# Re-timing of the background projection, transpose and output work across the steps of each tile in a raw-Bass GRU kernel, with the accompanying waits and epilogue

A Trainium2 kernel in raw Bass, reviewed for correctness before it was run.

## The reference

~~~python
import numpy as np
import jax
import jax.numpy as jnp
def _softmax(x, axis=-1):
    return jax.nn.softmax(x, axis=axis)
def _gelu(x):
    return jax.nn.gelu(x, approximate=True)
def _silu(x):
    return jax.nn.silu(x)
def _sigmoid(x):
    return jax.nn.sigmoid(x)
def _layernorm(x, axis=-1, eps=1e-05):
    m = jnp.mean(x, axis=axis, keepdims=True)
    v = jnp.var(x, axis=axis, keepdims=True)
    return (x - m) / jnp.sqrt(v + eps)
def _scatter_add(tgt, idx, src, axis=0):
    return tgt.at[idx].add(src)
def _segment_sum(src, seg, n):
    return jax.ops.segment_sum(src, seg, n)
kernel_name = 'mk_cond_resid_d1_seqx_r2_73e926'
def setup_inputs(seed: int=0):
    np.random.seed(seed)
    _w = jnp.asarray
    def _rec_inputs():
        import jax
        import jax.numpy as jnp
        _rk = jax.random.key(seed)
        x = 0.0001044 + 1 * jax.random.normal(jax.random.fold_in(_rk, 1), (16, 512, 512), jnp.float32)
        _lenS = 512 - jax.random.randint(jax.random.fold_in(_rk, 7), (16,), 0, max(1, 512 // 4) + 1, jnp.int32)
        _lenS2 = 512 - jax.random.randint(jax.random.fold_in(_rk, 8), (16,), 0, max(1, 512 // 4) + 1, jnp.int32)
        cond_1024 = 0.00141218 + 0.997886 * jax.random.normal(jax.random.fold_in(_rk, 11), (16, 512), jnp.float32)
        return (x, cond_1024)
    x, cond_1024 = _rec_inputs()
    def _L0_cond_setup():
        import jax, jax.numpy as jnp
        import numpy as np
        B, T, C = (64, 256, 512)
        key = jax.random.key(seed)
        ks = jax.random.split(key, 17)
        s_in = 1.0 / np.sqrt(C)
        def lin(kw, kb, fan_in):
            s = 1.0 / np.sqrt(fan_in)
            W = jax.random.uniform(kw, (C, fan_in), jnp.float32, -s, s)
            b = jax.random.uniform(kb, (C,), jnp.float32, -s, s)
            return (W, b)
        Wxz, bxz = lin(ks[0], ks[1], C)
        Whz, bhz = lin(ks[2], ks[3], C)
        Wxr, bxr = lin(ks[4], ks[5], C)
        Whr, bhr = lin(ks[6], ks[7], C)
        Wxh, bxh = lin(ks[8], ks[9], C)
        Whh, bhh = lin(ks[10], ks[11], C)
        Whq, bhq = lin(ks[12], ks[13], C)
        X = jax.random.normal(ks[14], (B, T, C), jnp.float32)
        h0 = jax.random.normal(ks[15], (B, C), jnp.float32)
        return {'X': X, 'h0': h0, 'Wxz': Wxz, 'bxz': bxz, 'Whz': Whz, 'bhz': bhz, 'Wxr': Wxr, 'bxr': bxr, 'Whr': Whr, 'bhr': bhr, 'Wxh': Wxh, 'bxh': bxh, 'Whh': Whh, 'bhh': bhh, 'Whq': Whq, 'bhq': bhq}
    _L0_cond_all = _L0_cond_setup()
    _L0_cond_in = {k: v for k, v in _L0_cond_all.items() if k in ('Wxz', 'bxz', 'Whz', 'bhz', 'Wxr', 'bxr', 'Whr', 'bhr', 'Wxh', 'bxh', 'Whh', 'bhh', 'Whq', 'bhq')}
    del _L0_cond_all
    return {'x': x, 'cond_1024': cond_1024, 'L0_cond_Wxz': _L0_cond_in['Wxz'], 'L0_cond_bxz': _L0_cond_in['bxz'], 'L0_cond_Whz': _L0_cond_in['Whz'], 'L0_cond_bhz': _L0_cond_in['bhz'], 'L0_cond_Wxr': _L0_cond_in['Wxr'], 'L0_cond_bxr': _L0_cond_in['bxr'], 'L0_cond_Whr': _L0_cond_in['Whr'], 'L0_cond_bhr': _L0_cond_in['bhr'], 'L0_cond_Wxh': _L0_cond_in['Wxh'], 'L0_cond_bxh': _L0_cond_in['bxh'], 'L0_cond_Whh': _L0_cond_in['Whh'], 'L0_cond_bhh': _L0_cond_in['bhh'], 'L0_cond_Whq': _L0_cond_in['Whq'], 'L0_cond_bhq': _L0_cond_in['bhq']}
def reference(x, cond_1024, L0_cond_Wxz, L0_cond_bxz, L0_cond_Whz, L0_cond_bhz, L0_cond_Wxr, L0_cond_bxr, L0_cond_Whr, L0_cond_bhr, L0_cond_Wxh, L0_cond_bxh, L0_cond_Whh, L0_cond_bhh, L0_cond_Whq, L0_cond_bhq):
    import jax
    import jax.numpy as jnp
    def _L0_cond_ref(X, h0, Wxz, bxz, Whz, bhz, Wxr, bxr, Whr, bhr, Wxh, bxh, Whh, bhh, Whq, bhq):
        import jax, jax.numpy as jnp
        import numpy as np
        B, T, C = (64, 256, 512)
        Xz = jnp.einsum('btc,hc->tbh', X, Wxz) + bxz
        Xr = jnp.einsum('btc,hc->tbh', X, Wxr) + bxr
        Xh = jnp.einsum('btc,hc->tbh', X, Wxh) + bxh
        def step(H, xs):
            xz, xr, xh = xs
            Z = jax.nn.sigmoid(xz + H @ Whz.T + bhz)
            R = jax.nn.sigmoid(xr + H @ Whr.T + bhr)
            H_tilda = jnp.tanh(xh + R * H @ Whh.T + bhh)
            H_new = Z * H + (1.0 - Z) * H_tilda
            Y = H_new @ Whq.T + bhq
            return (H_new, Y)
        _, Ys = jax.lax.scan(step, h0, (Xz, Xr, Xh))
        return jnp.transpose(Ys, (1, 0, 2))
    x = x + _L0_cond_ref(x, cond_1024, L0_cond_Wxz, L0_cond_bxz, L0_cond_Whz, L0_cond_bhz, L0_cond_Wxr, L0_cond_bxr, L0_cond_Whr, L0_cond_bhr, L0_cond_Wxh, L0_cond_bxh, L0_cond_Whh, L0_cond_bhh, L0_cond_Whq, L0_cond_bhq)
    return x
_drawn_inputs = setup_inputs
def setup_inputs(seed=0):
    import zlib
    import numpy as np
    out = dict(_drawn_inputs(seed))
    spreads = {}
    factors = {'cond_1024': 3.353,
     'L0_cond_bxz': 22.801,
     'L0_cond_Whz': 4.098,
     'L0_cond_bhz': 24.378,
     'L0_cond_Wxr': 8.0,
     'L0_cond_bxr': 200.0,
     'L0_cond_Whr': 8.0,
     'L0_cond_bhr': 200.0,
     'L0_cond_bxh': 4.701,
     'L0_cond_bhh': 4.614}
    for name, (base, spread) in spreads.items():
        noise = np.random.default_rng([zlib.crc32(name.encode()), seed]).standard_normal(out[name].shape)
        drawn = base * np.exp(spread * noise) if base else spread * noise
        out[name] = jnp.asarray(drawn.astype(out[name].dtype))
    for name, factor in factors.items():
        out[name] = (out[name] * factor).astype(out[name].dtype)
    return out
~~~

## The kernel before

This version passed the check below.

~~~python
from contextlib import ExitStack
import concourse.bass as bass
from concourse import mybir
F32 = mybir.dt.float32
F32R = mybir.dt.float32r
BF16 = mybir.dt.bfloat16
ALU = mybir.AluOpType
ACT = mybir.ActivationFunctionType
P = 128
G = 4
Q = 32
B = 16
TS = P // B
UNROLL = 2
R_PARTS = [(0, 1), (1, 4)]
S_PARTS = [(0, 1), (1, 4)]
NR, NS = len(R_PARTS), len(S_PARTS)
HI, LO = range(2)
R, Z, H = range(3)
RT, ZT, Y, T = range(3, 7)
JOB_BANK = {R: 0, Z: 1, RT: 2, H: 3, ZT: 0, Y: 1, T: 2}
INJECT = "inject"
PROJECT = ([(HI, w, m) for m in range(G) for w in (HI, LO)] + [(LO, HI, m) for m in range(G)])
UNITS = {job: PROJECT for job in (R, Z, H, Y)} | {job: list(range(G)) for job in (RT, ZT, T)}
BACKGROUND = [
    ([(R, 0, 1)], [(R, 1, 7)]),
    ([(R, 7, 8)], [INJECT, (R, 8, 12), (Z, 0, 1)]),
    ([(Z, 1, 2)], [(Z, 2, 8)]),
    ([(Z, 8, 9)], [INJECT, (RT, 0, 4), (Z, 9, 12)]),
    ([(H, 0, 1)], [(H, 1, 8)]),
    ([(H, 8, 9)], [INJECT, (H, 9, 12), (ZT, 0, 4)]),
    ([(Y, 0, 1)], [(Y, 1, 8)]),
    ([(Y, 8, 9)], [INJECT, (Y, 9, 12), (T, 0, 4)]),
]
SCALAR_JOBS = {0: ["x_hi"], 1: ["states_hi"], 4: [RT], 6: [ZT]}
VECTOR_JOBS = {0: [Y], 1: ["x_lo"], 2: [R], 3: ["residual"], 4: [Z], 5: ["states_lo"], 6: [H]}
def gru(nc, x, h0, w_x, b_x, w_h, b_h, w_q, b_q, out):
    batch, steps, chans = x.shape
    assert batch == B and chans == G * P
    tiles = steps // TS
    turns = tiles // UNROLL
    with ExitStack() as ctx:
        def sb(name, shape, dt=F32):
            return ctx.enter_context(nc.sbuf_tensor(name, shape, dt))
        def bank(name):
            return ctx.enter_context(nc.psum_tensor(name, [P, 512], F32))
        def sem(name):
            return ctx.enter_context(nc.semaphore(name))
        mats = [*w_x, w_q, *w_h]
        n_split = 4
        w_raw = sb("w_raw", [P, len(mats), G, chans])
        w_split = [sb(f"w_split{a}", [P, n_split, G, chans], F32R) for a in (HI, LO)]
        w_gate = sb("w_gate", [P, 3, G, chans])
        ident = sb("ident", [P, P])
        bias_raw = sb("bias_raw", [P, 3, chans])
        bias_gate = sb("bias_gate", [P, 3, chans])
        bias_out = sb("bias_out", [P, chans])
        pick = sb("pick", [P, TS // 2, Q])
        x_in = sb("x_in", [P, 2, chans])
        x_rows = sb("x_rows", [P, 3, chans])
        y_out = sb("y_out", [P, 2, chans])
        x_part = [sb(f"x_part{a}", [P, G, P], F32R) for a in (HI, LO)]
        states = sb("states", [P, 2, G, B, TS])
        states_part = [sb(f"states_part{a}", [P, G, P], F32R) for a in (HI, LO)]
        x_gate = sb("x_gate", [P, 2, 2, TS, G, B])
        h0_in = sb("h0_in", [P, P])
        state = sb("state", [P, G, B])
        reset_state = sb("reset_state", [P, G, Q])
        pre_t = [sb(f"pre_t{g}", [P, G, Q]) for g in range(3)]
        pre_sum = [sb(f"pre_sum{g}", [P, G, B]) for g in range(2)]
        r_gate = sb("r_gate", [P, G, B])
        z_gate = sb("z_gate", [P, G, B])
        z_not = sb("z_not", [P, G, B])
        cand = sb("cand", [P, G, B])
        kept = sb("kept", [P, G, B])
        fresh = sb("fresh", [P, G, B])
        pre = [bank(f"pre{g}") for g in range(2)]
        pre_h = [bank(f"pre_h{n}") for n in range(2)]
        job_bank = [bank(f"job{n}") for n in range(4)]
        banks = [*pre, *pre_h, *job_bank]
        zeroed = sem("zeroed")
        ident_ready = sem("ident_ready")
        w_loaded = [sem(f"w_loaded{m}") for m in range(len(mats))]
        bias_loaded = sem("bias_loaded")
        bias_ready = sem("bias_ready")
        pick_ready = sem("pick_ready")
        zeros_ready = sem("zeros_ready")
        h0_loaded = sem("h0_loaded")
        h0_turned = sem("h0_turned")
        w_turned = sem("w_turned")
        w_hi_ready = sem("w_hi_ready")
        bank_free = [sem(f"bank_free{n}") for n in range(8)]
        x_loaded = [sem("x_loaded0"), sem("x_loaded1")]
        names = ("xr", "xz", "xh", "xr_t", "xz_t", "y", "x_t")
        job_done = [sem(f"done_{n}") for n in names]
        job_copied = [sem(f"copied_{n}") for n in names]
        x_hi_ready = sem("x_hi_ready")
        states_hi_ready = sem("states_hi_ready")
        states_lo_ready = sem("states_lo_ready")
        residual_put = sem("residual_put")
        pre_done = [sem("r_pre_done"), sem("z_pre_done"), sem("h_pre_done")]
        pre_turned = [sem("r_pre_turned"), sem("z_pre_turned"), sem("h_pre_turned")]
        pre_summed = [sem("r_pre_summed"), sem("z_pre_summed")]
        r_ready = sem("r_ready")
        z_ready = sem("z_ready")
        z_not_ready = sem("z_not_ready")
        cand_ready = sem("cand_ready")
        reset_ready = sem("reset_ready")
        kept_ready = sem("kept_ready")
        fresh_ready = sem("fresh_ready")
        state_ready = sem("state_ready")
        state_kept = sem("state_kept")
        stored = [sem("stored0"), sem("stored1")]
        block = ctx.enter_context(nc.Block())
        def by_block(t):
            if t.shape[-1] == P:
                return t.rearrange("p (i m) -> p m i", m=G)
            return t.rearrange("p (j i m) -> p j m i", j=G, m=G)
        def ordered(for_gate, to, of):
            return (to.rearrange("p (j m i) -> p j m i", j=G, m=G), by_block(of)) if for_gate else (to, of)
        def turnable(t, m):
            return t.rearrange("p (c m) -> p m c", m=G)[:, m, :]
        x_v = x.rearrange("b (n t) c -> n b t c", t=TS)
        out_v = out.rearrange("b (n t) c -> n b t c", t=TS)
        def tile_loop(eng, tile):
            for par in range(UNROLL):
                tile(0, par, first=True, last=False)
            with eng.Fori(1, turns - 1) as i:
                for par in range(UNROLL):
                    tile(i, par, first=False, last=False)
            for par in range(UNROLL):
                tile(turns - 1, par, first=False, last=True)
        @block.sync
        def _(sp):
            def load(n, par):
                sp.dma_start(x_in[:, par, :], x_v[n]).then_inc(x_loaded[par], 16)
            def store(n, par):
                sp.dma_start(out_v[n], y_out[:, par, :]).then_inc(stored[par], 16)
            def tile(i, par, first, last):
                n = i * UNROLL + par
                if not first:
                    sp.wait_ge(job_copied[Y], n - 1)
                    store(n - 2, par)
                if not last:
                    sp.wait_ge(residual_put, n + 1)
                    load(n + 2, par)
            sp.wait_ge(zeroed, 1)
            for par in range(2):
                load(par, par)
            for j in range(G):
                sp.dma_start(h0_in[Q * j:Q * j + B, :], h0[:, P * j:P * (j + 1)]).then_inc(h0_loaded, 16)
            for a, b in enumerate((b_x, b_h)):
                for g in range(3):
                    sp.dma_start((bias_gate if a == 0 else bias_raw)[:, g, :],
                                 b[g].rearrange("(a n) -> a n", a=1).to_broadcast([P, chans])
                                 ).then_inc(bias_loaded, 16)
            sp.dma_start(bias_out[:], b_q.rearrange("(a n) -> a n", a=1).to_broadcast([P, chans])
                         ).then_inc(bias_loaded, 16)
            tile_loop(sp, tile)
            for par in range(2):
                sp.wait_ge(job_copied[Y], tiles - 1 + par)
                store(tiles - 2 + par, par)
            for par in range(2):
                sp.wait_ge(stored[par], tiles // 2 * 16)
        @block.gpsimd
        def _(pool):
            nc.gpsimd.memset(h0_in[:], 0.0).then_inc(zeroed, 1)
            nc.gpsimd.memset(ident[:], 0.0).then_inc(ident_ready, 1)
            pool.wait_ge(ident_ready, 1)
            nc.gpsimd.affine_select(out=ident[:], in_=ident[:], compare_op=ALU.not_equal, fill=1.0,
                                    base=0, pattern=[[-1, P]], channel_multiplier=1
                                    ).then_inc(ident_ready, 1)
            pool.wait_ge(ident_ready, 2)
            rows = ident[:].rearrange("p (b q s) -> p q s b", b=B, s=2)
            for q in range(TS // 2):
                nc.gpsimd.tensor_copy(pick[:, q, :].rearrange("p (s b) -> p s b", s=2), rows[:, q]
                                      ).then_inc(pick_ready, 1)
        @block.tensor
        def _(pe):
            def unit(job, k, par):
                to = job_bank[JOB_BANK[job]]
                u = UNITS[job][k]
                if job == T:
                    mm = nc.tensor.transpose(to[:, P * u:P * (u + 1)], turnable(x_in[:, par, :], u), ident[:])
                elif job in (RT, ZT):
                    mm = nc.tensor.transpose(to[:, P * u:P * (u + 1)], turnable(x_rows[:, job - RT, :], u),
                                             ident[:])
                else:
                    a, w, m = u
                    of = states_part if job == Y else x_part
                    mat = 3 if job == Y else job
                    mm = nc.tensor.matmul(to[:], of[a][:, m, :], w_split[w][:, mat, m, :],
                                          start=(k == 0), stop=(k == len(UNITS[job]) - 1))
                if k == len(UNITS[job]) - 1:
                    mm.then_inc(job_done[job], 1)
            def wait_for(job, k, n, i, par, first, last):
                if job in (R, Z, H) and k == 0:
                    pe.wait_ge(x_hi_ready, n + 2)
                    if job == R:
                        pe.wait_ge(job_copied[ZT], n + 1)
                    elif job == H:
                        pe.wait_ge(job_copied[H], n + 1)
                    elif not first:
                        pe.wait_ge(job_copied[Y], n - 1)
                elif job in (R, Z, H) and UNITS[job][k] == (LO, HI, 0):
                    pe.wait_ge(job_copied[T], n + 2)
                elif job in (RT, ZT) and k == 0:
                    pe.wait_ge(job_copied[job - RT], n + 2)
                    pe.wait_ge(job_copied[T if job == RT else R], n + 2)
                elif job == Y and k == 0:
                    if last and par == 1:
                        pe.wait_ge(job_copied[Y], n - 1)
                    else:
                        pe.wait_ge(job_copied[Z], n + 2)
                    pe.wait_ge(states_hi_ready, n)
                elif job == Y and UNITS[job][k] == (LO, HI, 0):
                    pe.wait_ge(states_lo_ready, n)
                elif job == T and k == 0:
                    pe.wait_ge(x_loaded[par], (i + 2) * 16)
                    pe.wait_ge(job_copied[RT], n + 2)
            def inject(par, q, buf):
                for j in range(G):
                    nc.tensor.matmul(pre_h[buf][Q * j:Q * (j + 1), 0:P], pick[:, q, :],
                                     x_rows[:, H, P * j:P * (j + 1)], start=True, stop=False,
                                     skip_group_check=True)
            def recur(g, t):
                for m in range(G):
                    for h, (a, _) in enumerate(S_PARTS):
                        if m == a and g == R:
                            pe.wait_ge(state_ready, t * NS + h + 1)
                    for j in range(G):
                        mm = nc.tensor.matmul(pre[g][Q * j:Q * j + B, 0:P], state[:, m, :],
                                              w_gate[:, g, m, P * j:P * (j + 1)], start=(m == 0),
                                              stop=(m == G - 1))
                mm.then_inc(pre_done[g], 1)
            def recur_h(t, s, buf):
                for m in range(G):
                    for h, (a, _) in enumerate(R_PARTS):
                        if m == a:
                            pe.wait_ge(reset_ready, t * NR + h + 1)
                    st = reset_state[:, m, B:Q] if s == 0 else reset_state[:, m, :]
                    for j in range(G):
                        mm = nc.tensor.matmul(pre_h[buf][Q * j:Q * j + st.shape[-1], 0:P], st,
                                              w_gate[:, H, m, P * j:P * (j + 1)], start=False,
                                              stop=(m == G - 1), skip_group_check=True)
                mm.then_inc(pre_done[H], 1)
            def background(units, n, i, par, step, first, last):
                for unit_run in units:
                    if unit_run == INJECT:
                        q = (step // 2 + 1) % (TS // 2)
                        if q == 0 and last and par == 1:
                            continue
                        if q == 0:
                            pe.wait_ge(job_copied[H], n + 2)
                        inject(par, q, (step // 2 + 1) % 2)
                        continue
                    job, a, b = unit_run
                    if job == Y and first and par == 0:
                        continue
                    if job == T and last or job not in (Y, T) and last and par == 1:
                        continue
                    for k in range(a, b):
                        wait_for(job, k, n, i, par, first, last)
                        unit(job, k, par)
            def tile(i, par, first, last):
                n = i * UNROLL + par
                for step in range(TS):
                    t = n * TS + step
                    recur(R, t)
                    recur(Z, t)
                    background(BACKGROUND[step][0], n, i, par, step, first, last)
                    recur_h(t, step % 2, step // 2 % 2)
                    background(BACKGROUND[step][1], n, i, par, step, first, last)
            pe.wait_ge(ident_ready, 2)
            for n in range(len(mats) * G):
                mat, m = divmod(n, G)
                if m == 0:
                    pe.wait_ge(w_loaded[mat], 16)
                if n >= 8:
                    pe.wait_ge(bank_free[n % 8], n // 8)
                for j in range(G):
                    mm = nc.tensor.transpose(banks[n % 8][:, P * j:P * (j + 1)],
                                             turnable(w_raw[:, mat, j, :], m), ident[:])
                mm.then_inc(w_turned, 1)
            for n in range(8):
                pe.wait_ge(bank_free[n], (len(mats) * G - 1 - n) // 8 + 1)
            pe.wait_ge(pick_ready, TS // 2)
            pe.wait_ge(zeros_ready, 1)
            for par in range(2):
                pe.wait_ge(x_loaded[par], 16)
                if par == 1:
                    pe.wait_ge(job_copied[RT], 1)
                for k in range(G):
                    unit(T, k, par)
                if par == 0:
                    pe.wait_ge(x_hi_ready, 1)
                    pe.wait_ge(job_copied[T], 1)
                    for g in (R, Z, H):
                        for k in range(len(PROJECT)):
                            unit(g, k, 0)
                    for g in (R, Z):
                        pe.wait_ge(job_copied[g], 1)
                        for k in range(G):
                            unit(RT + g, k, 0)
                    pe.wait_ge(job_copied[H], 1)
                    inject(0, 0, 0)
            tile_loop(pe, tile)
            pe.wait_ge(job_copied[Y], tiles - 1)
            pe.wait_ge(states_hi_ready, tiles)
            pe.wait_ge(states_lo_ready, tiles)
            for k in range(len(UNITS[Y])):
                unit(Y, k, 0)
        @block.scalar
        def _(act):
            for m, w in enumerate(mats):
                act.dma_start(w_raw[:, m], w.rearrange("(j n) c -> n j c", j=G)).then_inc(w_loaded[m], 16)
            for n in range(len(mats) * G):
                mat, m = divmod(n, G)
                if mat < n_split:
                    act.wait_ge(w_turned, n + 1)
                    to, of = ordered(mat == H, w_split[HI][:, mat, m, :], banks[n % 8][:])
                    nc.scalar.copy(to, of).then_inc(w_hi_ready, 1)
                elif n % 2:
                    act.wait_ge(w_turned, n + 1)
                    to, of = ordered(True, w_gate[:, mat - n_split, m, :], banks[n % 8][:])
                    nc.scalar.copy(to, of).then_inc(bank_free[n % 8], 1)
            def copy_x_hi(n):
                act.wait_ge(job_done[T], n + 1)
                nc.scalar.copy(x_part[HI][:].rearrange("p m c -> p (m c)"), job_bank[JOB_BANK[T]][:]
                               ).then_inc(x_hi_ready, 1)
            def copy_x_gate(job, n, par):
                act.wait_ge(job_done[job], n + 1)
                nc.scalar.copy(x_gate[:, par, job - RT],
                               job_bank[JOB_BANK[job]][:].rearrange("p (m b t) -> p t m b", m=G, b=B)
                               ).then_inc(job_copied[job], 1)
            def copy_states_hi(n, par):
                act.wait_ge(state_kept, n * TS + TS)
                nc.scalar.copy(states_part[HI][:].rearrange("p m c -> p (m c)"),
                               states[:, par].rearrange("p m b t -> p (m b t)")).then_inc(states_hi_ready, 1)
            def tile(i, par, first, last):
                n = i * UNROLL + par
                for step in range(TS):
                    t = n * TS + step
                    for job in SCALAR_JOBS.get(step, []):
                        if job == "x_hi" and not (first and par == 0) and not (last and par == 1):
                            copy_x_hi(n + 1)
                        elif job in (RT, ZT) and not (last and par == 1):
                            copy_x_gate(job, n + 1, 1 - par)
                        elif job == "states_hi" and not (first and par == 0):
                            copy_states_hi(n - 1, 1 - par)
                    for h, (a, b) in enumerate(R_PARTS):
                        act.wait_ge(pre_summed[R], t * NR + h + 1)
                        nc.scalar.activation(r_gate[:, a:b], pre_sum[R][:, a:b], ACT.Sigmoid).then_inc(r_ready, 1)
                    act.wait_ge(pre_summed[Z], t + 1)
                    nc.scalar.activation(z_gate[:], pre_sum[Z][:], ACT.Sigmoid).then_inc(z_ready, 1)
                    nc.scalar.activation(z_not[:], pre_sum[Z][:], ACT.Sigmoid, scale=-1.0).then_inc(z_not_ready, 1)
                    own = slice(B * (step % 2), B * (step % 2) + B)
                    for h, (a, b) in enumerate(S_PARTS):
                        act.wait_ge(pre_turned[H], t * NS + h + 1)
                        nc.scalar.activation(cand[:, a:b], pre_t[H][:, a:b, own], ACT.Tanh).then_inc(cand_ready, 1)
                    if step == 0 and not (first and par == 0):
                        if not first:
                            act.wait_ge(states_lo_ready, n - 1)
                    act.wait_ge(state_ready, (t + 2) * NS)
                    nc.scalar.copy(states[:, par, :, :, step], state[:]).then_inc(state_kept, 1)
            copy_x_hi(0)
            for g in (R, Z):
                copy_x_gate(RT + g, 0, 0)
            copy_x_hi(1)
            tile_loop(act, tile)
            copy_states_hi(tiles - 1, 1)
        @block.vector
        def _(dve):
            nc.vector.memset(reset_state[:], 0.0).then_inc(zeros_ready, 1)
            for n in range(len(mats) * G):
                mat, m = divmod(n, G)
                if mat < n_split:
                    dve.wait_ge(w_hi_ready, n + 1)
                    to, of = ordered(mat == H, w_split[LO][:, mat, m, :], banks[n % 8][:])
                    hi, _ = ordered(mat == H, w_split[HI][:, mat, m, :].bitcast(F32), banks[n % 8][:])
                    nc.vector.tensor_tensor(to, of, hi, ALU.subtract).then_inc(bank_free[n % 8], 1)
                elif n % 2 == 0:
                    dve.wait_ge(w_turned, n + 1)
                    to, of = ordered(True, w_gate[:, mat - n_split, m, :], banks[n % 8][:])
                    nc.vector.tensor_copy(to, of).then_inc(bank_free[n % 8], 1)
            dve.wait_ge(bias_loaded, 7 * 16)
            for g in range(3):
                nc.vector.tensor_tensor(bias_gate[:, g], bias_gate[:, g], bias_raw[:, g], ALU.add
                                        ).then_inc(bias_ready, 1)
            dve.wait_ge(h0_loaded, G * 16)
            nc.vector.transpose(pre_t[R][:], by_block(h0_in[:])).then_inc(h0_turned, 1)
            dve.wait_ge(h0_turned, 1)
            for a, b in S_PARTS:
                nc.vector.tensor_copy(state[:, a:b], pre_t[R][:, a:b, 0:B]).then_inc(state_ready, 1)
            def take_x_lo(n):
                dve.wait_ge(x_hi_ready, n + 1)
                nc.vector.tensor_tensor(x_part[LO][:].rearrange("p m c -> p (m c)"), job_bank[JOB_BANK[T]][:],
                                        x_part[HI][:].rearrange("p m c -> p (m c)").bitcast(F32), ALU.subtract
                                        ).then_inc(job_copied[T], 1)
            def take_states_lo(n, par):
                dve.wait_ge(states_hi_ready, n + 1)
                nc.vector.tensor_tensor(states_part[LO][:].rearrange("p m c -> p (m c)"),
                                        states[:, par].rearrange("p m b t -> p (m b t)"),
                                        states_part[HI][:].rearrange("p m c -> p (m c)").bitcast(F32),
                                        ALU.subtract).then_inc(states_lo_ready, 1)
            def add_bias(g, n):
                dve.wait_ge(job_done[g], n + 1)
                bias = bias_gate[:, g, :]
                to, of = x_rows[:, g, :], job_bank[JOB_BANK[g]][:]
                if g == H:
                    bias = by_block(bias)
                    to, of = (v.rearrange("p (j m i) -> p j m i", j=G, m=G) for v in (to, of))
                nc.vector.tensor_tensor(to, of, bias, ALU.add).then_inc(job_copied[g], 1)
            def put_residual(i, n, par, first):
                if not first:
                    dve.wait_ge(stored[par], i * 16)
                nc.vector.tensor_tensor(y_out[:, par, :], x_in[:, par, :], bias_out[:], ALU.add
                                        ).then_inc(residual_put, 1)
            def add_residual(n, par):
                dve.wait_ge(job_done[Y], n + 1)
                dve.wait_ge(residual_put, n + 1)
                nc.vector.tensor_tensor(y_out[:, par, :], job_bank[JOB_BANK[Y]][:], y_out[:, par, :], ALU.add
                                        ).then_inc(job_copied[Y], 1)
            def turn_pre(g, t, of, parts):
                dve.wait_ge(pre_done[g], t + 1)
                for a, b in parts:
                    nc.vector.transpose(pre_t[g][:, a:b].rearrange("p m b -> p (m b)"), of[:, Q * a:Q * b]
                                        ).then_inc(pre_turned[g], 1)
            def sum_pre(g, t, par, step, parts):
                turn_pre(g, t, pre[g], parts)
                for h, (a, b) in enumerate(parts):
                    dve.wait_ge(pre_turned[g], t * len(parts) + h + 1)
                    nc.vector.tensor_tensor(pre_sum[g][:, a:b], pre_t[g][:, a:b, 0:B],
                                            x_gate[:, par, g, step, a:b], ALU.add).then_inc(pre_summed[g], 1)
            def tile(i, par, first, last):
                n = i * UNROLL + par
                for step in range(TS):
                    t = n * TS + step
                    for job in VECTOR_JOBS.get(step, []):
                        if job == Y and not first:
                            add_residual(n - 2, par)
                        elif job == "x_lo" and not (first and par == 0) and not (last and par == 1):
                            take_x_lo(n + 1)
                        elif job == "states_lo" and not (first and par == 0):
                            take_states_lo(n - 1, 1 - par)
                        elif job == "residual":
                            put_residual(i, n, par, first)
                        elif job in (R, Z, H) and not (last and par == 1):
                            add_bias(job, n + 1)
                    if step == 0:
                        dve.wait_ge(job_copied[ZT], n + 1)
                    sum_pre(R, t, par, step, R_PARTS)
                    for h, (a, b) in enumerate(R_PARTS):
                        dve.wait_ge(r_ready, t * NR + h + 1)
                        if h == 0:
                            dve.wait_ge(state_ready, (t + 1) * NS)
                        nc.vector.tensor_tensor(reset_state[:, a:b, B:Q], r_gate[:, a:b], state[:, a:b],
                                                ALU.mult).then_inc(reset_ready, 1)
                    sum_pre(Z, t, par, step, [(0, G)])
                    dve.wait_ge(z_ready, t + 1)
                    nc.vector.tensor_tensor(kept[:], z_gate[:], state[:], ALU.mult).then_inc(kept_ready, 1)
                    turn_pre(H, t, pre_h[step // 2 % 2], S_PARTS)
                    dve.wait_ge(z_not_ready, t + 1)
                    for h, (a, b) in enumerate(S_PARTS):
                        dve.wait_ge(cand_ready, t * NS + h + 1)
                        nc.vector.tensor_tensor(fresh[:, a:b], z_not[:, a:b], cand[:, a:b], ALU.mult
                                                ).then_inc(fresh_ready, 1)
                    dve.wait_ge(kept_ready, t + 1)
                    if not (first and par == 0 and step == 0):
                        dve.wait_ge(state_kept, t)
                    for h, (a, b) in enumerate(S_PARTS):
                        dve.wait_ge(fresh_ready, t * NS + h + 1)
                        nc.vector.tensor_tensor(state[:, a:b], fresh[:, a:b], kept[:, a:b], ALU.add
                                                ).then_inc(state_ready, 1)
            take_x_lo(0)
            for g in (R, Z, H):
                dve.wait_ge(bias_ready, g + 1)
                add_bias(g, 0)
            take_x_lo(1)
            tile_loop(dve, tile)
            add_residual(tiles - 2, 0)
            take_states_lo(tiles - 1, 1)
            add_residual(tiles - 1, 1)
_W = "L0_cond_"
_INS = ["x", "cond_1024"] + [_W + n for n in ("Wxr", "Wxz", "Wxh", "bxr", "bxz", "bxh", "Whr", "Whz", "Whh",
                                              "bhr", "bhz", "bhh", "Whq", "bhq")]
def kernel(**inputs):
    import numpy as _np
    import concourse.bacc as _bacc
    from concourse import mybir as _mybir
    from concourse.bass_utils import run_bass_kernel_spmd as _run
    nc = _bacc.Bacc("TRN2", target_bir_lowering=False, num_devices=1)
    arrays, a = {}, {}
    for name in _INS:
        v = _np.ascontiguousarray(inputs[name])
        arrays[f"in_{name}"] = v
        a[name] = nc.dram_tensor(f"in_{name}", v.shape, _mybir.dt.from_np(v.dtype), kind="ExternalInput").ap()
    shape = inputs["x"].shape
    out = nc.dram_tensor("out", shape, _mybir.dt.float32, kind="ExternalOutput").ap()
    def of(kind):
        return [a[f"{_W}{kind}{g}"] for g in "rzh"]
    gru(nc, a["x"], a["cond_1024"], of("Wx"), of("bx"), of("Wh"), of("bh"), a[_W + "Whq"], a[_W + "bhq"], out)
    r = _run(nc, [arrays], core_ids=[0])
    return r.results[0]["out"]
~~~

## The change

The change spreads the TensorE background jobs (input projections, gate-row transposes, output projection, x transposes) more evenly over the eight recurrent steps of a tile. Each result is then ready a step before the ScalarE or VectorE job that evacuates it. The output projection and the x transpose now begin in step 7 of one tile and finish in step 0 of the next, and the z-gate copy moves to step 0 of the tile that uses it. Waits on `states_lo_ready`, `job_done[Y]`, `job_copied[RT]` and `job_copied[ZT]`, the first/last guards and the epilogue are adapted to that shift.

~~~diff
--- before.py
+++ after.py
@@ -22,19 +22,19 @@
 INJECT = "inject"
 PROJECT = ([(HI, w, m) for m in range(G) for w in (HI, LO)] + [(LO, HI, m) for m in range(G)])
 UNITS = {job: PROJECT for job in (R, Z, H, Y)} | {job: list(range(G)) for job in (RT, ZT, T)}
 BACKGROUND = [
-    ([(R, 0, 1)], [(R, 1, 7)]),
-    ([(R, 7, 8)], [INJECT, (R, 8, 12), (Z, 0, 1)]),
-    ([(Z, 1, 2)], [(Z, 2, 8)]),
-    ([(Z, 8, 9)], [INJECT, (RT, 0, 4), (Z, 9, 12)]),
-    ([(H, 0, 1)], [(H, 1, 8)]),
-    ([(H, 8, 9)], [INJECT, (H, 9, 12), (ZT, 0, 4)]),
-    ([(Y, 0, 1)], [(Y, 1, 8)]),
-    ([(Y, 8, 9)], [INJECT, (Y, 9, 12), (T, 0, 4)]),
+    ([(T, 2, 4)], [(Y, 5, 12)]),
+    ([], [INJECT, (R, 0, 5)]),
+    ([], [(R, 5, 12)]),
+    ([(RT, 0, 1)], [INJECT, (RT, 1, 2), (Z, 0, 5)]),
+    ([(RT, 2, 3)], [(Z, 5, 12)]),
+    ([(RT, 3, 4)], [INJECT, (H, 0, 5), (ZT, 0, 1)]),
+    ([(ZT, 1, 3)], [(H, 5, 12)]),
+    ([(ZT, 3, 4)], [INJECT, (Y, 0, 5), (T, 0, 2)]),
 ]
-SCALAR_JOBS = {0: ["x_hi"], 1: ["states_hi"], 4: [RT], 6: [ZT]}
-VECTOR_JOBS = {0: [Y], 1: ["x_lo"], 2: [R], 3: ["residual"], 4: [Z], 5: ["states_lo"], 6: [H]}
+SCALAR_JOBS = {0: [ZT], 1: ["x_hi"], 3: ["states_hi"], 6: [RT]}
+VECTOR_JOBS = {1: [Y], 2: ["x_lo"], 3: [R], 4: ["residual"], 5: [Z], 6: ["states_lo"], 7: [H]}
 def gru(nc, x, h0, w_x, b_x, w_h, b_h, w_q, b_q, out):
     batch, steps, chans = x.shape
     assert batch == B and chans == G * P
     tiles = steps // TS
@@ -176,13 +176,13 @@
                 nc.gpsimd.tensor_copy(pick[:, q, :].rearrange("p (s b) -> p s b", s=2), rows[:, q]
                                       ).then_inc(pick_ready, 1)
         @block.tensor
         def _(pe):
-            def unit(job, k, par):
+            def unit(job, k, x_par=0):
                 to = job_bank[JOB_BANK[job]]
                 u = UNITS[job][k]
                 if job == T:
-                    mm = nc.tensor.transpose(to[:, P * u:P * (u + 1)], turnable(x_in[:, par, :], u), ident[:])
+                    mm = nc.tensor.transpose(to[:, P * u:P * (u + 1)], turnable(x_in[:, x_par, :], u), ident[:])
                 elif job in (RT, ZT):
                     mm = nc.tensor.transpose(to[:, P * u:P * (u + 1)], turnable(x_rows[:, job - RT, :], u),
                                              ident[:])
                 else:
@@ -213,9 +213,9 @@
                     else:
                         pe.wait_ge(job_copied[Z], n + 2)
                     pe.wait_ge(states_hi_ready, n)
                 elif job == Y and UNITS[job][k] == (LO, HI, 0):
-                    pe.wait_ge(states_lo_ready, n)
+                    pe.wait_ge(states_lo_ready, n - 1)
                 elif job == T and k == 0:
                     pe.wait_ge(x_loaded[par], (i + 2) * 16)
                     pe.wait_ge(job_copied[RT], n + 2)
             def inject(par, q, buf):
@@ -254,15 +254,17 @@
                             pe.wait_ge(job_copied[H], n + 2)
                         inject(par, q, (step // 2 + 1) % 2)
                         continue
                     job, a, b = unit_run
-                    if job == Y and first and par == 0:
+                    if job == Y and first and (par == 0 or step == 0):
                         continue
-                    if job == T and last or job not in (Y, T) and last and par == 1:
+                    if job != Y and last and (par == 1 or job == T and step > 0):
+                        continue
+                    if job == T and first and par == 0 and step == 0:
                         continue
                     for k in range(a, b):
                         wait_for(job, k, n, i, par, first, last)
-                        unit(job, k, par)
+                        unit(job, k, par if step else 1 - par)
             def tile(i, par, first, last):
                 n = i * UNROLL + par
                 for step in range(TS):
                     t = n * TS + step
@@ -296,21 +298,24 @@
                     pe.wait_ge(x_hi_ready, 1)
                     pe.wait_ge(job_copied[T], 1)
                     for g in (R, Z, H):
                         for k in range(len(PROJECT)):
-                            unit(g, k, 0)
+                            unit(g, k)
                     for g in (R, Z):
                         pe.wait_ge(job_copied[g], 1)
                         for k in range(G):
-                            unit(RT + g, k, 0)
+                            unit(RT + g, k)
                     pe.wait_ge(job_copied[H], 1)
                     inject(0, 0, 0)
             tile_loop(pe, tile)
+            pe.wait_ge(states_lo_ready, tiles - 1)
+            for k in range(BACKGROUND[0][1][0][1], len(PROJECT)):
+                unit(Y, k)
             pe.wait_ge(job_copied[Y], tiles - 1)
             pe.wait_ge(states_hi_ready, tiles)
             pe.wait_ge(states_lo_ready, tiles)
-            for k in range(len(UNITS[Y])):
-                unit(Y, k, 0)
+            for k in range(len(PROJECT)):
+                unit(Y, k)
         @block.scalar
         def _(act):
             for m, w in enumerate(mats):
                 act.dma_start(w_raw[:, m], w.rearrange("(j n) c -> n j c", j=G)).then_inc(w_loaded[m], 16)
@@ -332,10 +337,12 @@
                 act.wait_ge(job_done[job], n + 1)
                 nc.scalar.copy(x_gate[:, par, job - RT],
                                job_bank[JOB_BANK[job]][:].rearrange("p (m b t) -> p t m b", m=G, b=B)
                                ).then_inc(job_copied[job], 1)
-            def copy_states_hi(n, par):
+            def copy_states_hi(n, par, first=False):
                 act.wait_ge(state_kept, n * TS + TS)
+                if not first:
+                    act.wait_ge(job_done[Y], n)
                 nc.scalar.copy(states_part[HI][:].rearrange("p m c -> p (m c)"),
                                states[:, par].rearrange("p m b t -> p (m b t)")).then_inc(states_hi_ready, 1)
             def tile(i, par, first, last):
                 n = i * UNROLL + par
@@ -343,12 +350,14 @@
                     t = n * TS + step
                     for job in SCALAR_JOBS.get(step, []):
                         if job == "x_hi" and not (first and par == 0) and not (last and par == 1):
                             copy_x_hi(n + 1)
-                        elif job in (RT, ZT) and not (last and par == 1):
-                            copy_x_gate(job, n + 1, 1 - par)
+                        elif job == ZT and not (first and par == 0):
+                            copy_x_gate(ZT, n, par)
+                        elif job == RT and not (last and par == 1):
+                            copy_x_gate(RT, n + 1, 1 - par)
                         elif job == "states_hi" and not (first and par == 0):
-                            copy_states_hi(n - 1, 1 - par)
+                            copy_states_hi(n - 1, 1 - par, first)
                     for h, (a, b) in enumerate(R_PARTS):
                         act.wait_ge(pre_summed[R], t * NR + h + 1)
                         nc.scalar.activation(r_gate[:, a:b], pre_sum[R][:, a:b], ACT.Sigmoid).then_inc(r_ready, 1)
                     act.wait_ge(pre_summed[Z], t + 1)
@@ -447,16 +456,18 @@
                             put_residual(i, n, par, first)
                         elif job in (R, Z, H) and not (last and par == 1):
                             add_bias(job, n + 1)
                     if step == 0:
-                        dve.wait_ge(job_copied[ZT], n + 1)
+                        dve.wait_ge(job_copied[RT], n + 1)
                     sum_pre(R, t, par, step, R_PARTS)
                     for h, (a, b) in enumerate(R_PARTS):
                         dve.wait_ge(r_ready, t * NR + h + 1)
                         if h == 0:
                             dve.wait_ge(state_ready, (t + 1) * NS)
                         nc.vector.tensor_tensor(reset_state[:, a:b, B:Q], r_gate[:, a:b], state[:, a:b],
                                                 ALU.mult).then_inc(reset_ready, 1)
+                    if step == 0:
+                        dve.wait_ge(job_copied[ZT], n + 1)
                     sum_pre(Z, t, par, step, [(0, G)])
                     dve.wait_ge(z_ready, t + 1)
                     nc.vector.tensor_tensor(kept[:], z_gate[:], state[:], ALU.mult).then_inc(kept_ready, 1)
                     turn_pre(H, t, pre_h[step // 2 % 2], S_PARTS)
~~~

## The check

The check is the build for the chip, then a run in the instruction-level simulator with its race detector on. The run must end, and the outputs must be finite and agree with the reference within bounds. The ways it can end:

A. it passes
B. a data race: two accesses to the same memory (SBUF, PSUM or DRAM) that nothing orders, a PSUM bank conflict among them
C. a semaphore race: a wait that different increments can meet, or an increment or clear that is not ordered with a wait and can change what the wait sees
D. deadlock or hang: instructions wait on each other for ever, whether the build finds the cycle, the simulator stops, or the run times out
E. NaN or inf turns up in an output or on the way
F. wrong values: finite, but they differ from the reference by more than the check allows
G. a read of memory that was never written or still holds another tile's data, or an access out of bounds
H. the build refuses the kernel: no space, an operand or instruction that the hardware rules do not allow, or a check of the builder such as low-precision accumulation
I. the chip stops the program with an error

## The review, before the run

There are 64 tiles, 32 turns and n = 2i + par. The risk lies in jobs that now straddle two tiles and in the four shared job banks.

**Bank 1 (Z, Y).**
- Y(n-1) opens in tile n step 7 after `job_copied[Z], n + 2`. It closes in tile n+1 step 0.
- `add_residual(n - 2, par)` at VectorE step 1 needs `job_done[Y]` ≥ n-1, which PE reaches in step 0 of that tile.
- Z(n+1) in step 3 waits `job_copied[Y], n - 1`, which is exactly Y(0..n-2).
- In tile 1 that wait is skipped. The last user is then Z(1), and ZT(1) in tile 0 already waited `job_copied[Z]` ≥ 2.
- In tile 63, Y(62) waits `job_copied[Y]` ≥ 62, met at step 1.

**Bank 0 (R, ZT).** R(n+1) waits `job_copied[ZT], n + 1`. The copies are one in the prologue plus one at step 0 of each tile from 1, so n+1 by tile n. ZT waits `job_copied[R], n + 2`.

**Bank 2 (T, RT).** RT waits `job_copied[T], n + 2`, and x_lo follows x_hi, so both readers are done. T(n+2) waits `job_copied[RT], n + 2`, from ScalarE step 6.

**Bank 3 (H).** H is copied at VectorE step 7. Inject q=0 waits `job_copied[H], n + 2`. Inject q=3 reads the old `x_rows[:, H]` on PE before H raises `job_done[H]`, so the overwrite is ordered.

**Straddling T.** Units 2 and 3 run in step 0 with `par if step else 1 - par`, so they read the buffer of units 0 and 1. Tile 0 skips them. Tile 62 finishes T(63) in step 0 and skips T(64) in step 7. Tile 63 skips both. The next load into that `x_in` half waits for a residual two tiles later.

**states_part.**
- HI is now read by Y(n-2) units 5–7 in tile n step 0, and `copy_states_hi(n-1)` rewrites it at step 3. The new `act.wait_ge(job_done[Y], n)` evaluates to n-1, which is Y(0..n-2).
- The only call without that wait is tile 1, before any Y.
- VectorE's earlier read of HI is covered by `states_lo_ready, n - 1` at step 0.
- LO is rewritten at step 6 after `states_hi_ready`, hence after that Y.
- Unit 8 now runs one tile later, and `states_lo_ready, n - 1` is the matching count.

**x_part.** x_hi(n+1) follows `job_done[T]` n+2, which PE raises after H(n). Safe.

**x_gate.** RT lands in the other half at step 6. ZT lands at step 0, before VectorE's new wait ahead of `sum_pre(Z, …)`. Their regions are disjoint from the R reads running meanwhile, and the tile n-2 readers are covered by `pre_summed[Z]`.

**y_out.** `add_residual` runs at step 1, then the store, then `put_residual` at step 4 after `stored[par], i * 16`. The order is unchanged.

**Epilogue.** Tile 63 leaves Y(62) with units 0–4 issued. `BACKGROUND[0][1][0][1]` is 5, so units 5–11 follow after `states_lo_ready` ≥ 63, giving `job_done[Y]` = 63. That releases `copy_states_hi(63)` and `add_residual(62)`, then `take_states_lo(63)`, then Y(63). There is no cycle.

**Deadlock inside a tile.** Each background wait looks to an earlier step or to a job at the head of the same step. ZT unit 0 in step 5 needs VectorE's Z job at step 5, which needs only PE step 4. T in step 7 needs ScalarE's step 6 RT copy and a load issued after step 4. `states_hi` at step 3 needs Y from step 0. All are reachable.

**Accumulation.** Y is now open across the loop edge. Each body enters and leaves with Y at unit 5, and the first and last tiles agree. Nothing else writes bank 1 in between, so its written-bits survive; the Trainium skill's PSUM page confines a start matmul's clear to its own bank. Operands, shapes and the order of sums are unchanged.

The place that deserves the least trust is the Y group held open over the `Fori` back edge, with its `states_part` reuse. The counts close, and only an unusually strict group check could object.

A 89%, B 4%, C 1%, D 2%, E 0.5%, F 1.5%, G 0.5%, H 1%, I 0.5%

Forecast: A.

## The result

The version passed the check.

## Which parts matter

Each of these was run through the same check:

- the change without its part at lines 184 to 217 (from `mm = nc.tensor.transpose(to[:, P * u:P * (u + 1)], turnable(x_in[:, pa`) of the kernel before: deadlocked ("DeadlockException: Deadlock detected! / simulate(): machine quiescent with 14 timeline(s) still parked — deadlock: /   core 0 I-1420: parked on DeviceAcquire { device: Engine { engine: PE, component: WAIT_STAGE }, role: OTHER, parts: DeviceParts { mask: 65535, mode: 0 } }")
- the change without its part at lines 304 to 308 (from `unit(RT + g, k, 0)`) of the kernel before: deadlocked ("DeadlockException: Deadlock detected! / simulate(): machine quiescent with 6 timeline(s) still parked — deadlock: /   core 0 I-118: parked on SemWait { wait: SyncWait { sync_type: semaphore, id: 139, ant_name: Some("copied_y"), wait_mode: sem_ge_imm, wait_value: Some(63), wait_reg: None }, receive_overhead_ns: 0 }")
- the change without its part at lines 347 to 459 (from `elif job in (RT, ZT) and not (last and par == 1):`) of the kernel before: deadlocked ("DeadlockException: Deadlock detected! / simulate(): machine quiescent with 52 timeline(s) still parked — deadlock: /   core 0 I-3553: parked on SemWait { wait: SyncWait { sync_type: semaphore, id: 131, ant_name: Some("done_xz_t"), wait_mode: sem_ge_imm, wait_value: Some(2), wait_reg: None }, receive_overhead_ns: 8 }")

## Why

The riskiest move is Y, which now straddles two tiles. PE issues units 0–4 of Y(n-1) in step 7 of tile n and units 5–11 in step 0 of tile n+1. Only units 8–11 read `states_part[LO]`.

**The `states_lo_ready` count.** `take_states_lo(n - 1, …)` runs at VectorE step 6 of tile n and makes the count n. At step 0 of tile n the count is therefore n-1, which is what `pe.wait_ge(states_lo_ready, n - 1)` asks for Y(n-2).

Without the part that holds this line, the wait asks for n. Tiles 0 and 1 skip Y in step 0, so the first trip to meet it is tile 2, with the count at 1 and the wait at 2. PE would stand in the second list of step 0, before `recur(R, t)` of step 1. The increment stands at VectorE step 6 of the same tile, behind `dve.wait_ge(pre_done[g], t + 1)` for step 1. Each then waits for the other.

That run did deadlock with PE parked. Its message names no semaphore, but the part's other line is a transpose operand and contains no wait.

**The epilogue.** Inside the loop `add_residual(n - 2, par)` copies Y(0) to Y(61), so `job_copied[Y]` ends at 62. The new lines finish units 5–11 of Y(62) and raise `job_done[Y]` to 63 before `pe.wait_ge(job_copied[Y], tiles - 1)`.

Without them PE reaches that wait first. `add_residual(tiles - 2, 0)` on VectorE needs `job_done[Y]` at 63, which no earlier PE instruction gives. The tool shows a wait for `copied_y` at 63. The message does not name the engine, and SP's `sp.wait_ge(job_copied[Y], tiles - 1 + par)` asks for the same value at par 0; both are stuck by this reading.

**ZT at the head of step 0.** `copy_x_gate(ZT, n, par)` copies the current tile's gate and is skipped in tile 0, because the prologue copied ZT(0).

With the old branch under the new `SCALAR_JOBS`, tile 0 step 0 asks for ZT(1), that is `job_done[ZT]` at 2. PE raises that in step 7 of tile 0. ScalarE would stand before the first sigmoid, VectorE at `r_ready`, and PE at `reset_ready` in `recur_h` of step 0. The tool shows `done_xz_t` waiting for 2.

**The `job_done[Y]` wait in `copy_states_hi`.** In the loop, step 3 on ScalarE already follows Y's units of step 0 through `pre_done` and `pre_summed` of steps 1 and 2. The kernel before relied on such a chain.

After the loop there is no later `recur`. `copy_states_hi(tiles - 1, 1)` would need only `state_kept`, while PE may still read `states_part[HI]` in units 0–7 of Y(62), all of which stand after the last `recur_h`. Here `act.wait_ge(job_done[Y], n)` with n = 63 is what orders them. Leaving it out would by reading be a data race (not run).

**Banks.**
- Bank 1: from tile 2 on Z(n+1) waits `job_copied[Y], n - 1`, and up to tile 62 Y waits `job_copied[Z], n + 2`; in tile 63, which has no Z, Y waits `job_copied[Y], n - 1`. Between Y's two halves PE writes only the `pre`, `pre_h` and T banks.
- Bank 2: RT waits for x_lo's `job_copied[T]`, and T waits for `job_copied[RT]`.
- Bank 0: R waits `job_copied[ZT], n + 1`.

**The x half.** `par if step else 1 - par` keeps units 2 and 3 of T on the half that units 0 and 1 read. Plain `par` would by reading mix two tiles' x (not run).

**Not settled.** No run removes the `job_done[Y]` wait, the skip conditions in `background`, the bank waits or the x-half choice singly. Each part left out also held more than one edit.

## On a chip

A simulator pass does not show a chip run, and none is shown. The Y group held open across the `Fori` back edge rests on its written-bits surviving; the Trainium skill's page on PSUM says only TensorE instructions change them and that a starting matmul clears its own bank, and in the code nothing else on PE writes bank 1 in that gap. Whether the new spacing is faster rests on nothing shown.

## The review in hindsight

The forecast was right. The deciding steps were the counts. "`states_lo_ready, n - 1` is the matching count", the ZT tally of "one in the prologue plus one at step 0 of each tile from 1", and the epilogue's `job_done[Y]` = 63 are the three places where a part left out deadlocked.

One account is incomplete, that of `act.wait_ge(job_done[Y], n)`. The review presents it, with the right count, as the guard for the rewrite at step 3. There the chain from PE's later `recur` through `pre_done` and `pre_summed` already orders the two, and the kernel before had no such wait. The wait carries weight after the loop, where Y(62) units 0–7 have no `recur` behind them. The review mentions that call only in "That releases `copy_states_hi(63)`".

It gave least trust to the Y group over the back edge. The run passed, and no run tested that edge alone.

## What to carry to other kernels

When a job is moved across a tile boundary, recompute every wait count from the tile that now executes it: a count one too high deadlocked here, and so did a copy that asked for the next tile's result. Check that the epilogue issues the units the last tile left open, before any wait that depends on them. When the schedule table changes, change the branches that interpret it and their first-tile skips in the same step.
